# A change to a kernel

A Trainium2 kernel in raw Bass. Each change is traced through the code before it is run; then its result is given, and at the end why.

## The inputs

The reference program's inputs, by name, type and shape:

~~~text
L0_attn_x: float32 [2, 1024, 256]
L0_attn_Wqk: float32 [256, 256]
L0_attn_bqk: float32 [256]
L0_attn_Wv: float32 [256, 256]
L0_attn_bv: float32 [256]
L0_attn_Wu: float32 [256, 256]
L0_attn_bu: float32 [256]
L0_attn_Wo: float32 [256, 256]
L0_attn_bo: float32 [256]
L0_attn_ln_g: float32 [256]
L0_attn_ln_b: float32 [256]
L0_ffn_gate_w: float32 [8, 256]
L0_ffn_w1: float32 [8, 512, 256]
L0_ffn_w2: float32 [8, 256, 512]
L0_ffn_w3: float32 [8, 512, 256]
~~~

## The kernel

This version passes the check below. Parts that the changes do not touch are left out, as marked.

~~~python
import math
from contextlib import ExitStack
import concourse.bass as bass
from concourse import mybir
F32 = mybir.dt.float32
F16 = mybir.dt.float16
I32 = mybir.dt.int32
ALU = mybir.AluOpType
ACT = mybir.ActivationFunctionType
AX = mybir.AxisListType
P = 128
D = 256
KD = D // P
TOKENS = 2048
BATCHES = 2
TT = TOKENS // P
TB = TT // BATCHES
NP = TT // 2
HD = 16
E = 8
I = 512
IC = I // P
TOPK = 2
ST = TOPK * TOKENS // P + E - 1
PADS = ST - TOPK * TOKENS // P
WCOLS = 2 * KD * I + IC * D
W1, W3, W2 = 0, KD * I, 2 * KD * I
ROW = D + 2
AC = E + 4 * D
GATE, WU, WQ, WO = 0, E, E + D, E + 3 * D
SCALE = 64.0
K_SCALE = SCALE
V_SCALE = 2.0 * SCALE
KV_SCALE = 1.0 / K_SCALE
EPS = 1e-5
BIG = 1e30
CH = 4
XM = CH + (TT - CH) // 2
DVE_TURNED = (5, 9, 13)
DVE_LO = 13
POOL_COLS = W2 * 3 // 4
NEWTON = 3
ROUTE_WORDS = 3 * TT * E + 2 * TOPK * TT * E + 6 * TT + TOPK * TT + E * TT + 5 * E + E * E \
    + ST * (E - 1) + ST + PADS * E + PADS
RSQRT_OPS = 2 + 3 * NEWTON
def build(nc, x, wattn, wexp, params, bias_rows, out):
    ctx = ExitStack()
    with ctx:
        def sb(name, shape, dt=F32):
            return ctx.enter_context(nc.sbuf_tensor(name, shape, dt))
        def psum(name):
            return ctx.enter_context(nc.psum_tensor(name, [P, 512], F32))
        def sem(name):
            return ctx.enter_context(nc.semaphore(name))
        def view(base, start, shape, dt=F32):
            n = 1
            for s in shape:
                n *= s
            words = n if dt != F16 else n // 2
            v = base[:, start:start + words]
            if dt != F32:
                v = v.bitcast(dt)
            if len(shape) == 2:
                v = v.rearrange("p (a b) -> p a b", b=shape[1])
            if len(shape) == 3:
                v = v.rearrange("p (a b c) -> p a b c", b=shape[1], c=shape[2])
            return v
        regions = sb("regions", [P, (E + 2) * WCOLS])
        w16 = regions[:, 0:E * WCOLS].bitcast(F16).rearrange("p (e h c) -> p e h c", e=E, h=2)
        attn32 = view(regions, 9 * WCOLS, [KD * AC])
        wa16 = sb("wa16", [P, 2, KD * AC], F16)
        area = sb("area", [P, TT * D])
        xrow = sb("xrow", [P, TT, ROW])
        xT = sb("xT", [P, TT, 2 * KD, P], F16)
        uT = xT[:, :, :, :].rearrange("p t c i -> p (t c i)").bitcast(F32)
        kT = sb("kT", [P, TT, 2 * KD, P], F16)
        xn32 = kT[:, :, :, :].rearrange("p t c i -> p (t c i)").bitcast(F32).rearrange("p (t d) -> p t d", d=D)
        padrow = sb("padrow", [P, ROW])
        qv_bias = sb("qv_bias", [2, 2 * D])
        qv_bias32 = sb("qv_bias32", [2, 2 * D])
        qv_bias16 = sb("qv_bias16", [2, 2 * D], F16)
        row_no = sb("row_no", [2, 1])
        o_bias = sb("o_bias", [P, D])
        par = sb("par", [P, 3, KD])
        ident = sb("ident", [P, P], F16)
        strict = sb("strict", [P, P], F16)
        ones = sb("ones", [P, P], F16)
        kv_mask = sb("kv_mask", [P, P])
        rev = sb("rev", [P, E])
        before = sb("before", [P, E, E])
# ... lines 91 to 94 left out
        mv = sb("mv", [P, TT, 2])
        rstd = sb("rstd", [P, TT])
        m16 = sb("m16", [P, TT, E], F16)
        slot = sb("slot", [P, TOPK, TT], I32)
        gap_in = sb("gap_in", [P, TT])
        gate2 = sb("gate2", [P, TT])
        warm = sb("warm", [P, 1])
        padslot = sb("padslot", [P, PADS], I32)
        tile_expert = sb("tile_expert", [P, ST], I32)
        kv16 = sb("kv16", [P, BATCHES, 2, KD * P], F16)
        kvm = sb("kvm", [P, KD, P])
        log_scale = sb("log_scale", [P, 1])
        newton = sb("newton", [P, 2, TT])
        shift = sb("shift", [P, TT])
        kv32 = [view(area, 512 * r, [2 * D]) for r in range(CH)]
        krow = view(area, 2048, [CH, 2 * D], F16)
        n32 = view(area, 512, [2, D])
        n16 = view(area, 1024, [2, 2 * D], F16)
        yT = view(area, 1536, [KD, 2 * P])
        z32 = view(area, 2048, [KD * 2 * P])
        z16 = view(area, 2560, [2, KD * 2 * P], F16)
        fin = view(area, 3072, [2, D])
        stats2 = view(area, 3584, [2, 6])
        mv2 = view(area, 3600, [2, 2])
        rstd2 = view(area, 3608, [2])
        stage = regions[:, E * WCOLS:(E + 2) * WCOLS]
        xg = [view(stage, 256 * r, [2 * KD, P], F16) for r in range(4)]
        meta = [view(stage, 1024 + 4 * r, [2]) for r in range(4)]
        s32 = [view(stage, 1040 + 512 * r, [I]) for r in range(2)]
        h32 = [view(stage, 2064 + 512 * r, [I]) for r in range(2)]
        h16 = [view(stage, 3088 + 512 * r, [2, I], F16) for r in range(2)]
        ysb = [view(stage, 4112 + 256 * r, [D]) for r in range(2)]
        hT = [view(stage, 4624 + 512 * r, [2 * IC, P], F16) for r in range(2)]
        bank = [psum(f"bank{i}") for i in range(8)]
        ps_gate, ps_route, ps_total = bank[0], bank[1], bank[4]
        ps_qv, ps_kv = bank[2:4] + bank[6:8], bank[4:6]
        ps_x, ps_u = ps_qv, bank[0:2]
        ps_a, ps_b = bank[0:2], bank[2:4]
        ps_y = bank[4:6]
        ps_c0, ps_c1 = bank[6], bank[7]
        slots = nc.dram_tensor("slots", [ST * P, ROW], F32, kind="Internal").ap()
        x_first = sem("x_first")
        x_mid = sem("x_mid")
# ... lines 138 to 142 left out
        consts_ready = sem("consts_ready")
# ... lines 144 to 171 left out
        mask_ready = sem("mask_ready")
        totals_done = sem("totals_done")
        ranks_done = sem("ranks_done")
        gate_ready = sem("gate_ready")
        slot_ready = sem("slot_ready")
        scattered1 = [sem(f"scattered1_{g}") for g in range(TT // CH)]
        pads_scattered = sem("pads_scattered")
        gate2_placed = sem("gate2_placed")
        scattered2 = sem("scattered2")
        base_written = sem("base_written")
        qv_done = sem("qv_done")
        exps_ready = sem("exps_ready")
        kv32_ready = sem("kv32_ready")
        kh_ready = sem("kh_ready")
        kl_ready = sem("kl_ready")
        kT_done = sem("kT_done")
        kv_mm = sem("kv_mm")
        kvm_ready = sem("kvm_ready")
        kv_hi = sem("kv_hi")
# ... lines 191 to 193 left out
        hT_done = [sem(f"hT_done{r}") for r in range(2)]
        a_done = sem("a_done")
        b_done = sem("b_done")
        s_ready = sem("s_ready")
        h_ready = sem("h_ready")
        hh_ready = sem("hh_ready")
        hl_ready = sem("hl_ready")
        y_done = sem("y_done")
        y_ready = sem("y_ready")
        y_added = sem("y_added")
        u_done = sem("u_done")
        uT_ready = sem("uT_ready")
        gates_ready = sem("gates_ready")
        o_done = sem("o_done")
        c_stats = sem("c_stats")
        c_mv = sem("c_mv")
        c_rstd = sem("c_rstd")
        n_ready = sem("n_ready")
        nh_ready = sem("nh_ready")
# ... lines 213 to 218 left out
        f_done = sem("f_done")
        fin_ready = sem("fin_ready")
        fin_added = sem("fin_added")
        held = sem("held")
        def wait(eng, semaphore, value):
            if not (isinstance(value, int) and value <= 0):
                eng.wait_ge(semaphore, value)
        def is_first(s):
            return isinstance(s, int) and s == 0
        def hold(eng, semaphore, value):
            eng.wait_ge(semaphore, value)
            eng.sem_inc(held, 1)
        x_tiles = x.rearrange("(t p) d -> p t d", p=P)
        out_pairs = out[0:TOKENS, :].rearrange("(i j p) d -> p i j d", j=2, p=P)
        slot_tiles = slots.rearrange("(s p) c -> p s c", p=P)
        slots16 = slots.bitcast(F16).rearrange("(s p) c -> s p c", p=P)
        xrow16 = xrow[:, :, 0:D].bitcast(F16)
        STEPS = [(2, NP // BATCHES + 1, 0), (NP // BATCHES + 1, NP + 1, 1)]
        TAIL = range(4 * (NP + 1), ST)
        block = ctx.enter_context(nc.Block())
        @block.sync
        def _(sp):
            sp.dma_start(view(area, 0, [CH, D]), x_tiles[:, 0:CH, :]).then_inc(x_first, 16)
            sp.dma_start(qv_bias[:], bias_rows[0:2 * D].partition_broadcast(2)).then_inc(qv_bias_loaded, 16)
            sp.dma_start(view(area, CH * D, [XM - CH, D]), x_tiles[:, CH:XM, :]).then_inc(x_mid, 16)
            sp.dma_start(view(area, XM * D, [TT - XM, D]), x_tiles[:, XM:TT, :]).then_inc(x_last, 16)
            sp.dma_start(attn32, wattn).then_inc(attn_loaded, 16)
            sp.dma_start(par[:], params).then_inc(bias_loaded, 16)
            sp.dma_start(o_bias[:], bias_rows[2 * D:3 * D].partition_broadcast(P)).then_inc(bias_loaded, 16)
            def load_expert(e):
                sp.dma_start(regions[:, (e + 2) * WCOLS:(e + 3) * WCOLS], wexp[e]).then_inc(raw_loaded[e], 16)
            for e in range(E - 1):
                load_expert(e)
            sp.wait_ge(attn_lo, 1 + KD)
            load_expert(E - 1)
            def transpose_k(g):
                sp.wait_ge(kl_ready, CH * (g + 1))
                sp.dma_start_transpose(kT[:, CH * g:CH * (g + 1), :, :].rearrange("p t c i -> p (t c) i"),
                                       krow[:, :, :].rearrange("p t d -> p (t d)")).then_inc(kT_done, 16)
            transpose_k(0)
            transpose_k(1)
            sp.dma_start(out[0:TOKENS, :], x).then_inc(base_written, 16)
            sp.wait_ge(consts_ready, 1)
            sp.dma_start(out[TOKENS:TOKENS + P, :], padrow[:, 0:D]).then_inc(base_written, 16)
            transpose_k(2)
            for g in range(TT // CH):
                sp.wait_ge(scattered1[g], 16 * CH)
            sp.wait_ge(pads_scattered, 16 * PADS)
            sp.wait_ge(scattered2, 16 * TT)
            sp.wait_ge(w_lo, E - 2)
            def load_x(t, r, first=False):
                if not first:
                    hold(sp, b_done, t - 3)
                sp.dma_start_transpose(
                    xg[r], slots16[bass.ds(t, 1), :, 0:2 * D].rearrange("a p c -> (a p) c")
                ).then_inc(xg_loaded[r], 16)
            def slot_step(t, r, first=False, more=True):
                r2 = r % 2
                hold(sp, hl_ready, t + 1)
                if not (first and r < 2):
                    hold(sp, y_done, t - 1)
                sp.dma_start_transpose(hT[r2], h16[r2][:, :, :].rearrange("p h i -> p (h i)")
                                       ).then_inc(hT_done[r2], 16)
                if more:
                    load_x(t + 3, (r + 3) % 4, first and r == 0)
                if not first:
                    hold(sp, y_added, 16 * (t - 3))
                sp.dma_start(meta[r], slot_tiles[:, bass.ds(t, 1), D:ROW].rearrange("p a c -> p (a c)")
                             ).then_inc(meta_loaded[r], 16)
            for r in range(3):
                load_x(r, r, True)
            transpose_k(3)
            for r in range(4):
                slot_step(r, r, first=True)
            with sp.Fori(1, NP + 1) as s:
                for r in range(4):
                    slot_step(4 * s + r, r)
            for t in TAIL:
                slot_step(t, t % 4, more=t + 3 < ST)
            sp.wait_ge(y_added, 16 * ST)
            sp.wait_ge(fin_added, 16 * NP)
        @block.gpsimd
        def _(pool):
            g = nc.gpsimd
            g.memset(ident[:], 0.0).then_inc(pool_const, 1)
            g.memset(strict[:], 1.0).then_inc(pool_const, 1)
            g.memset(kv_mask[:], KV_SCALE / (K_SCALE * V_SCALE)).then_inc(pool_const, 1)
            g.memset(before[:], 1.0).then_inc(pool_const, 1)
            g.memset(padrow[:], 0.0).then_inc(pool_const, 1)
            g.memset(ones[:], 1.0).then_inc(pool_const, 1)
            g.iota(rev[:], pattern=[[-1, E]], base=E, channel_multiplier=0,
                   allow_small_or_imprecise_dtypes=True).then_inc(pool_const, 1)
            g.iota(step128[:], pattern=[[P, TT]], base=0, channel_multiplier=0,
                   allow_small_or_imprecise_dtypes=True).then_inc(pool_const, 1)
            g.iota(tile_no[:], pattern=[[1, ST]], base=0, channel_multiplier=0,
                   allow_small_or_imprecise_dtypes=True).then_inc(pool_const, 1)
            g.iota(pad_no[:], pattern=[[P, PADS]], base=0, channel_multiplier=1,
                   allow_small_or_imprecise_dtypes=True).then_inc(pool_const, 1)
            g.iota(xrow[:, :, D:D + 1].bitcast(I32), pattern=[[P, TT], [0, 1]], base=0,
                   channel_multiplier=1).then_inc(pool_const, 1)
            g.iota(row_no[:], pattern=[[0, 1]], base=0, channel_multiplier=1,
                   allow_small_or_imprecise_dtypes=True).then_inc(pool_const, 1)
            pool.wait_ge(pool_const, 12)
            g.affine_select(out=ident[:], in_=ident[:], compare_op=ALU.not_equal, fill=1.0, base=0,
                            pattern=[[-1, P]], channel_multiplier=1).then_inc(pool_const, 1)
            g.affine_select(out=strict[:], in_=strict[:], compare_op=ALU.is_gt, fill=0.0, base=0,
                            pattern=[[1, P]], channel_multiplier=-1).then_inc(pool_const, 1)
            g.affine_select(out=before[:], in_=before[:], compare_op=ALU.is_gt, fill=0.0, base=0,
                            pattern=[[1, E], [-1, E]], channel_multiplier=0).then_inc(pool_const, 1)
            blocks = kv_mask[:, :].rearrange("p (g d) -> p g d", d=HD)
            g.affine_select(out=blocks, in_=blocks, compare_op=ALU.is_ge, fill=0.0, base=0,
                            pattern=[[-HD, P // HD], [0, HD]], channel_multiplier=1).then_inc(pool_const, 1)
            g.iota(padrow[:, D:D + 1].bitcast(I32), pattern=[[0, 1]], base=TOKENS,
                   channel_multiplier=1).then_inc(pool_const, 1)
            pool.wait_ge(pool_const, 17)
            g.affine_select(out=blocks, in_=blocks, compare_op=ALU.is_ge, fill=0.0, base=HD - 1,
                            pattern=[[HD, P // HD], [0, HD]], channel_multiplier=-1).then_inc(consts_ready, 1)
            pool.wait_ge(qv_bias_loaded, 16)
            g.tensor_scalar(qv_bias[:, 0:D], qv_bias[:, 0:D], SCALE, SCALE, ALU.mult, ALU.add
                            ).then_inc(bias_scaled, 1)
            g.tensor_scalar(qv_bias[:, D:2 * D], qv_bias[:, D:2 * D], SCALE, None, ALU.mult
                            ).then_inc(bias_scaled, 1)
            for t in range(DVE_LO):
                pool.wait_ge(xh_ready, t + 1)
                g.tensor_tensor(xrow16[:, t, D:2 * D], xn32[:, t, :], xrow16[:, t, 0:D],
                                ALU.subtract).then_inc(xl_ready, 1)
            pool.wait_ge(bias_hi, 1)
            g.tensor_scalar(qv_bias32[:], qv_bias16[:], row_no[:, 0:1], None, ALU.mult).then_inc(bias_lo, 1)
            pool.wait_ge(bias_lo, 1)
            g.tensor_tensor(qv_bias16[:], qv_bias[:], qv_bias32[:], ALU.subtract).then_inc(bias_lo, 1)
            pool.wait_ge(w_scaled, 1)
            g.tensor_tensor(w16[:, 0, 1, 0:POOL_COLS], regions[:, 2 * WCOLS:2 * WCOLS + POOL_COLS],
                            w16[:, 0, 0, 0:POOL_COLS], ALU.subtract).then_inc(w_lo_pool, 1)
            def scatter(index, row):
                return g.indirect_dma_start(slots, bass.IndirectOffsetOnAxis(ap=index, axis=0), row, None)
            pool.wait_ge(slot_ready, 1)
            pool.wait_ge(xl_ready, DVE_LO)
            pool.wait_ge(xl_dve, TT - DVE_LO)
            pool.wait_ge(gate_ready, 2)
            for t in range(TT):
                scatter(slot[:, 0, t:t + 1], xrow[:, t, :]).then_inc(scattered1[t // CH], 16)
            pool.wait_ge(slot_ready, 2)
            for c in range(PADS):
                scatter(padslot[:, c:c + 1], padrow[:]).then_inc(pads_scattered, 16)
            for c in range(TT // CH):
                pool.wait_ge(gate2_placed, c + 1)
                for t in range(CH * c, CH * (c + 1)):
                    scatter(slot[:, 1, t:t + 1], xrow[:, t, :]).then_inc(scattered2, 16)
            def add_expert(t, r, r2):
                hold(pool, y_ready, t + 1)
                g.indirect_dma_start(out, bass.IndirectOffsetOnAxis(ap=meta[r][:, 0:1].bitcast(I32), axis=0),
                                     ysb[r2], None, compute_op=ALU.add).then_inc(y_added, 16)
                pool.wait_ge(y_added, 16 * (t + 1))
            def add_attention(p):
                hold(pool, fin_ready, p + 1)
                g.dma_start(out_pairs[:, bass.ds(p, 1), :, :].rearrange("p a j d -> p (a j) d"), fin,
                            accum_op=ALU.add).then_inc(fin_added, 16)
                pool.wait_ge(fin_added, 16 * (p + 1))
            def step(s):
                add_expert(4 * s, 0, 0)
                add_expert(4 * s + 1, 1, 1)
                if not is_first(s):
                    add_attention(s - 1)
                add_expert(4 * s + 2, 2, 0)
                add_expert(4 * s + 3, 3, 1)
            pool.wait_ge(base_written, 32)
            step(0)
            step(1)
            for lo, hi, b in STEPS:
                with pool.Fori(lo, hi) as s:
                    step(s)
            for t in TAIL:
                add_expert(t, t % 4, t % 2)
        @block.scalar
        def _(act):
            a = nc.scalar
            act.wait_ge(log_scale_set, 1)
            a.activation(warm[:], log_scale[:], ACT.Exp).then_inc(warm_done, 1)
            act.wait_ge(bias_scaled, 2)
            a.activation(qv_bias16[:], qv_bias[:], ACT.Copy).then_inc(bias_hi, 1)
            def x_hi(t):
                act.wait_ge(xn_ready, t + 1)
                a.activation(xrow16[:, t, 0:D], xn32[:, t, :], ACT.Copy).then_inc(xh_ready, 1)
            def xT_out(t):
                act.wait_ge(x_turned, t + 1)
                a.activation(xT[:, t, :, :].rearrange("p c i -> p (c i)"), ps_x[t % CH][:],
                             ACT.Copy).then_inc(xT_act, 1)
            act.wait_ge(shift_ready, 1)
            for t in range(CH):
                a.activation(xn32[:, t, :], view(area, t * D, [D]), ACT.Identity, bias=shift[:, t:t + 1],
                             scale=rstd[:, t:t + 1]).then_inc(xn_ready, 1)
                x_hi(t)
            for t in range(CH):
                xT_out(t)
            act.wait_ge(attn_loaded, 16)
            a.activation(wa16[:, 0, :], attn32, ACT.Copy, scale=SCALE).then_inc(attn_hi, 1)
            x_hi(CH)
            x_hi(CH + 1)
# ... lines 417 to 423 left out
            def raw(e):
                return regions[:, (e + 2) * WCOLS:(e + 3) * WCOLS]
            def hi(e):
                act.wait_ge(raw_loaded[e], 16)
                a.activation(w16[:, e, 0, :], raw(e), ACT.Copy, scale=SCALE).then_inc(w_hi, 1)
            hi(0)
            act.wait_ge(w_hi, 1)
            part = raw(0)[:, 0:POOL_COLS]
            a.activation(part, part, ACT.Copy, scale=SCALE).then_inc(w_scaled, 1)
            act.wait_ge(gap_ready, 1)
            a.activation(gate2[:], gap_in[:], ACT.Exp, scale=1.0 / SCALE).then_inc(gexp_ready, 1)
# ... lines 435 to 446 left out
            def halves(i, tiles=range(CH)):
                if i > 0:
                    act.wait_ge(kT_done, 16 * i)
                for r in tiles:
                    t = CH * i + r
                    act.wait_ge(kv32_ready, 2 * (t + 1))
                    a.activation(krow[:, r, 0:D], kv32[r][:, 0:D], ACT.Copy, bias=-SCALE
                                 ).then_inc(kh_ready, 1)
                    a.activation(kv32[r][:, 0:D], kv32[r][:, 0:D], ACT.Copy, bias=-SCALE
                                 ).then_inc(kh_ready, 1)
            def kv_halves(b):
                act.wait_ge(kvm_ready, 2 * (b + 1))
                a.activation(kv16[:, b, 0, :], kvm[:, :, :].rearrange("p c d -> p (c d)"), ACT.Copy
                             ).then_inc(kv_hi, 1)
            def u_out(p):
                act.wait_ge(u_done, p + 1)
                if p == 0:
                    act.wait_ge(bias_loaded, 32)
                for c in range(KD):
                    a.activation(uT[:, (p * KD + c) * 2 * P:(p * KD + c + 1) * 2 * P],
                                 ps_u[p % 2][:, c * 2 * P:(c + 1) * 2 * P], ACT.Identity,
                                 bias=par[:, 0, c:c + 1], scale=1.0 / SCALE).then_inc(uT_ready, 1)
# ... lines 469 to 500 left out
            kv_halves(1)
            def silu(t, r2):
                act.wait_ge(a_done, t + 1)
                wait(act, h_ready, t - 1)
                a.activation(s32[r2], ps_a[r2][:], ACT.Silu, scale=1.0 / SCALE).then_inc(s_ready, 1)
            def h_hi(t, r2, visit2):
                act.wait_ge(h_ready, t + 1)
                wait(act, hT_done[r2], 16 * visit2)
                a.activation(h16[r2][:, 0, :], h32[r2], ACT.Copy).then_inc(hh_ready, 1)
            def y_out(t, r, r2, visit):
                act.wait_ge(y_done, t + 1)
                act.wait_ge(meta_loaded[r], 16 * (visit + 1))
                wait(act, y_added, 16 * (t - 1))
                a.activation(ysb[r2], ps_y[r2][:, 0:D], ACT.Copy, scale=meta[r][:, 1:2]
                             ).then_inc(y_ready, 1)
            def u_gates(p):
                pair = uT[:, bass.ds(p * KD * 2 * P, KD * 2 * P)]
                if is_first(p):
                    act.wait_ge(uT_ready, KD * NP)
                a.activation(pair, pair, ACT.Silu).then_inc(gates_ready, 1)
            def n_hi(p):
                act.wait_ge(n_ready, 2 * (p + 1))
                if is_first(p):
                    act.wait_ge(kT_done, 16 * (TT // CH))
                wait(act, nT_done, p)
                a.activation(n16[:, :, 0:D], n32, ACT.Copy).then_inc(nh_ready, 1)
            def y_norm(p):
                act.wait_ge(nT_done, p + 1)
                wait(act, z_ready, p)
                for c in range(KD):
                    a.activation(yT[:, c, :], ps_c0[:, c * 2 * P:(c + 1) * 2 * P], ACT.Identity,
                                 bias=par[:, 2, c:c + 1], scale=par[:, 1, c:c + 1]).then_inc(yT_ready, 1)
            def z_hi(p):
                act.wait_ge(z_ready, p + 1)
                wait(act, f_done, p)
                a.activation(z16[:, 0, :], z32, ACT.Copy).then_inc(zh_ready, 1)
            def step(s, b):
                t = 4 * s
                p = None if is_first(s) else s - 1
                silu(t, 0)
                h_hi(t, 0, 2 * s)
                if p is not None:
                    u_gates(p)
                    y_out(t - 2, 2, 0, s - 1)
                silu(t + 1, 1)
                if p is not None:
                    n_hi(p)
                h_hi(t + 1, 1, 2 * s)
                if p is not None:
                    y_out(t - 1, 3, 1, s - 1)
                silu(t + 2, 0)
                h_hi(t + 2, 0, 2 * s + 1)
                y_out(t, 0, 0, s)
                if p is not None:
                    y_norm(p)
                    z_hi(p)
                silu(t + 3, 1)
                h_hi(t + 3, 1, 2 * s + 1)
                y_out(t + 1, 1, 1, s)
# ... lines 560 to 572 left out
        def _(dve):
# ... lines 574 to 577 left out
                def link(instruction):
                    n[0] = n[0] + 1
                    instruction.then_inc(done, 1)
                    dve.wait_ge(done, n[0])
# ... lines 582 to 603 left out
            def rows(t0, n):
                for t in range(t0, t0 + n):
                    v.tensor_scalar(xn32[:, t, :], area[:, t * D:(t + 1) * D], rstd[:, t:t + 1], shift[:, t:t + 1],
                                    ALU.mult, ALU.add).then_inc(xn_ready, 1)
            def attn_part(chunks, c0, c1):
                def cols(u):
                    return u.rearrange("p (k c) -> p k c", c=AC)[:, chunks, c0:c1]
                v.scalar_tensor_tensor(cols(wa16[:, 1, :]), cols(attn32), SCALE, cols(wa16[:, 0, :]),
                                       ALU.mult, ALU.subtract).then_inc(attn_lo, 1)
            def x_lo_dve(t):
                dve.wait_ge(xh_ready, t + 1)
                v.tensor_tensor(xrow16[:, t, D:2 * D], xn32[:, t, :], xrow16[:, t, 0:D],
                                ALU.subtract).then_inc(xl_dve, 1)
            def xT_out_dve(t):
                dve.wait_ge(x_turned, t + 1)
                v.tensor_copy(xT[:, t, :, :].rearrange("p c i -> p (c i)"), ps_x[t % CH][:]
                              ).then_inc(xT_dve, 1)
# ... lines 621 to 633 left out
            def expert_lo(e):
                dve.wait_ge(w_hi, e + 1)
                v.scalar_tensor_tensor(w16[:, e, 1, :], regions[:, (e + 2) * WCOLS:(e + 3) * WCOLS], SCALE,
                                       w16[:, e, 0, :], ALU.mult, ALU.subtract).then_inc(w_lo, 1)
            def k_map(t):
                r = t % CH
                dve.wait_ge(exps_ready, 2 * t + 2)
                v.scalar_tensor_tensor(kv32[r][:, 0:D], kv32[r][:, 0:D], SCALE, ps_qv[r][:, 0:D],
                                       ALU.min, ALU.max).then_inc(kv32_ready, 1)
            def v_map(t):
                r = t % CH
                dve.wait_ge(exps_ready, 2 * t + 2)
                v.scalar_tensor_tensor(kv32[r][:, D:2 * D], kv32[r][:, D:2 * D], 1.0,
                                       ps_qv[r][:, D:2 * D], ALU.add, ALU.mult).then_inc(kv32_ready, 1)
            def kv_maps(i):
                for t in range(CH * i, CH * (i + 1)):
                    k_map(t)
                    v_map(t)
            at = [TT * D - ROUTE_WORDS]
            def tmp(shape):
                n = 1
                for s in shape:
                    n *= s
                at[0] += n
                return view(area, at[0] - n, shape)
            count = [0]
            def chain(instruction, meanwhile=None, t=0):
                count[0] += 1
                instruction.then_inc(route_step, 1)
                if meanwhile:
                    meanwhile(t)
                dve.wait_ge(route_step, count[0])
            sc2, pick, dest = [tmp([TT, E]) for _ in range(3)]
            hits, part = [tmp([TOPK, TT * E]) for _ in range(2)]
            hit1, hit2 = [hits[:, k, :].rearrange("p (t e) -> p t e", e=E) for k in range(TOPK)]
            first, second, i1, i2, gap, ge1 = [tmp([TT]) for _ in range(6)]
            slotf = tmp([TOPK, TT])
            over = tmp([E, TT])
            tiles, base, end, lower, freed = [tmp([E]) for _ in range(5)]
            sums = tmp([E, E])
            expf = tmp([ST, E - 1])
            expn = tmp([ST])
            padf = tmp([PADS, E])
            padn = tmp([PADS])
            def per_tile(u):
                return u.unsqueeze(2).broadcast_to([P, TT, E])
            def per_expert(u):
                return u.unsqueeze(1).broadcast_to([P, TT, E])
            dve.wait_ge(consts_ready, 1)
            dve.wait_ge(scores_done, TT)
            sc = ps_gate[:, 0:TT * E].rearrange("p (t e) -> p t e", e=E)
            chain(v.tensor_reduce(first, sc, AX.X, ALU.max))
# ... lines 686 to 690 left out
            chain(v.tensor_reduce(second, sc2, AX.X, ALU.max))
            v.tensor_tensor(gap_in[:], second, first, ALU.subtract).then_inc(gap_ready, 1)
            chain(v.tensor_tensor(hit2, sc2, per_tile(second), ALU.is_equal))
            chain(v.tensor_tensor(pick, hit2, per_expert(rev[:]), ALU.mult))
            chain(v.tensor_reduce(i2, pick, AX.X, ALU.max))
            chain(v.tensor_tensor(hit2, per_expert(rev[:]), per_tile(i2), ALU.is_equal))
            v.tensor_tensor(m16[:], hit1, hit2, ALU.add).then_inc(mask_ready, 1)
            def first_expert_rest(_):
                dve.wait_ge(w_hi, 1)
                v.scalar_tensor_tensor(w16[:, 0, 1, POOL_COLS:WCOLS],
                                       regions[:, 2 * WCOLS + POOL_COLS:3 * WCOLS], SCALE,
                                       w16[:, 0, 0, POOL_COLS:WCOLS], ALU.mult, ALU.subtract
                                       ).then_inc(w_lo_0, 1)
            dve.wait_ge(gexp_ready, 1)
            chain(v.tensor_scalar(ge1, gate2[:], SCALE, SCALE, ALU.mult, ALU.add))
            chain(v.reciprocal(gap, ge1))
            v.tensor_copy(xrow[:, :, D + 1:D + 2], gap.unsqueeze(2)).then_inc(gate_ready, 1)
            v.tensor_tensor(gate2[:], gate2[:], gap, ALU.mult).then_inc(gate_ready, 1)
            dve.wait_ge(totals_done, 1)
            total = ps_total[:, 0:E]
# ... lines 711 to 721 left out
            chain(v.tensor_reduce(slotf.rearrange("p k t -> p (k t)"),
                                  part.rearrange("p k (t e) -> p (k t) e", e=E), AX.X, ALU.add))
            v.tensor_copy(slot[:], slotf).then_inc(slot_ready, 1)
            chain(v.tensor_tensor(sums, before[:], total.unsqueeze(1).broadcast_to([P, E, E]), ALU.mult), k_map, 0)
            chain(v.tensor_reduce(lower, sums, AX.X, ALU.add), v_map, 0)
            chain(v.scalar_tensor_tensor(freed, base, float(P), lower, ALU.mult, ALU.subtract), k_map, 1)
            chain(v.tensor_tensor(padf, pad_no[:].unsqueeze(2).broadcast_to([P, PADS, E]),
                                  freed.unsqueeze(1).broadcast_to([P, PADS, E]), ALU.is_ge), v_map, 1)
            chain(v.tensor_tensor(padf, padf, total.unsqueeze(1).broadcast_to([P, PADS, E]), ALU.mult),
                  first_expert_rest)
            chain(v.tensor_reduce(padn, padf, AX.X, ALU.add))
            v.tensor_tensor(padslot[:], padn, pad_no[:], ALU.add).then_inc(slot_ready, 1)
            chain(v.tensor_tensor(end, base, tiles, ALU.add), k_map, 2)
            chain(v.tensor_tensor(expf, end[:, 0:E - 1].unsqueeze(1).broadcast_to([P, ST, E - 1]),
                                  tile_no[:].unsqueeze(2).broadcast_to([P, ST, E - 1]), ALU.is_le), v_map, 2)
            chain(v.tensor_reduce(expn, expf, AX.X, ALU.add), k_map, 3)
            v.tensor_copy(tile_expert[:], expn).then_inc(slot_ready, 1)
            def k_lo(i):
                for r in range(CH):
                    t = CH * i + r
                    dve.wait_ge(kh_ready, 2 * (t + 1))
                    v.tensor_tensor(krow[:, r, D:2 * D], kv32[r][:, 0:D], krow[:, r, 0:D],
                                    ALU.subtract).then_inc(kl_ready, 1)
            def kv_blocks(b):
                dve.wait_ge(kv_mm, TB * (b + 1))
                if b > 0:
                    dve.wait_ge(kv_ready, b)
                for c in range(KD):
                    v.tensor_tensor(kvm[:, c, :], ps_kv[c][:, 0:P], kv_mask[:], ALU.mult
                                    ).then_inc(kvm_ready, 1)
            def kv_lo(b):
                dve.wait_ge(kv_hi, b + 1)
                v.tensor_tensor(kv16[:, b, 1, :], kvm[:, :, :].rearrange("p c d -> p (c d)"),
                                kv16[:, b, 0, :], ALU.subtract).then_inc(kv_ready, 1)
            def second_gates(c):
                dve.wait_ge(scattered1[c], 16 * CH)
                v.tensor_copy(xrow[:, CH * c:CH * (c + 1), D + 1:D + 2],
                              gate2[:, CH * c:CH * (c + 1)].unsqueeze(2)).then_inc(gate2_placed, 1)
            v_map(3)
            expert_lo(1)
# ... lines 762 to 780 left out
            kv_lo(1)
            def h_mul(t, r2):
                dve.wait_ge(b_done, t + 1)
                dve.wait_ge(s_ready, t + 1)
                wait(dve, hh_ready, t - 1)
                v.scalar_tensor_tensor(h32[r2], ps_b[r2][:], 1.0 / SCALE, s32[r2],
                                       ALU.mult, ALU.mult).then_inc(h_ready, 1)
            def h_lo(t, r2):
                dve.wait_ge(hh_ready, t + 1)
                v.tensor_tensor(h16[r2][:, 1, :], h32[r2], h16[r2][:, 0, :], ALU.subtract
                                ).then_inc(hl_ready, 1)
            def center(p):
# ... lines 793 to 795 left out
                for j in range(2):
                    v.bn_stats(stats2[:, j, :], ps_c1[:, j * D:(j + 1) * D]).then_inc(c_stats, 1)
                for j in range(2):
                    hold(dve, c_stats, 2 * p + j + 1)
# ... lines 800 to 803 left out
                for j in range(2):
                    v.tensor_scalar(n32[:, j, :], ps_c1[:, j * D:(j + 1) * D], mv2[:, j, 0:1],
                                    rstd2[:, j:j + 1], ALU.subtract, ALU.mult).then_inc(n_ready, 1)
            def n_lo(p):
                dve.wait_ge(nh_ready, p + 1)
                v.tensor_tensor(n16[:, :, D:2 * D], n32, n16[:, :, 0:D], ALU.subtract
                                ).then_inc(nl_ready, 1)
            def z_mul(p):
                dve.wait_ge(yT_ready, 2 * (p + 1))
                dve.wait_ge(gates_ready, p + 1)
                v.tensor_tensor(z32, yT[:, :, :].rearrange("p c t -> p (c t)"),
                                uT[:, bass.ds(p * KD * 2 * P, KD * 2 * P)], ALU.mult).then_inc(z_ready, 1)
            def z_lo(p):
                dve.wait_ge(zh_ready, p + 1)
                v.tensor_tensor(z16[:, 1, :], z32, z16[:, 0, :], ALU.subtract).then_inc(zl_ready, 1)
            def finish(p):
                dve.wait_ge(f_done, p + 1)
                wait(dve, fin_added, 16 * p)
                v.scalar_tensor_tensor(fin, ps_c1[:, :].rearrange("p (j d) -> p j d", d=D), 1.0 / SCALE,
                                       o_bias[:].unsqueeze(1).broadcast_to([P, 2, D]),
                                       ALU.mult, ALU.add).then_inc(fin_ready, 1)
            def step(s, b):
                t = 4 * s
                p = None if is_first(s) else s - 1
                h_mul(t, 0)
                h_lo(t, 0)
                if p is not None:
                    center(p)
                h_mul(t + 1, 1)
                h_lo(t + 1, 1)
                if p is not None:
                    n_lo(p)
                h_mul(t + 2, 0)
                h_lo(t + 2, 0)
                if p is not None:
                    z_mul(p)
                    z_lo(p)
                h_mul(t + 3, 1)
                h_lo(t + 3, 1)
                if p is not None:
                    finish(p)
# ... lines 845 to 854 left out
        def _(pe):
            mm = nc.tensor.matmul
            PASSES = ((0, 0), (0, 1), (1, 0))
# ... lines 858 to 868 left out
            def wait_xT(t):
                if t in DVE_TURNED:
                    pe.wait_ge(xT_dve, DVE_TURNED.index(t) + 1)
                else:
                    pe.wait_ge(xT_act, t + 1 - sum(u < t for u in DVE_TURNED))
            def score(t):
                wait_xT(t)
                for k in range(KD):
                    for n, (w, d) in enumerate(PASSES):
                        last = mm(ps_gate[:, t * E:(t + 1) * E], xT[:, t, KD * d + k, :],
                                  wa16[:, w, k * AC + GATE:k * AC + GATE + E],
                                  start=(k == 0 and n == 0), stop=(k == KD - 1 and n == 2))
                last.then_inc(scores_done, 1)
# ... lines 882 to 890 left out
            def qv(t):
                r = t % CH
                wait(pe, kv32_ready, 2 * (t + 1 - CH))
                mm(ps_qv[r][:], ones[0:2, :], qv_bias16[:], start=True, stop=False)
                for k in range(KD):
                    for n, (w, d) in enumerate(PASSES):
                        last = mm(ps_qv[r][:], xT[:, t, KD * d + k, :],
                                  wa16[:, w, k * AC + WQ:k * AC + WQ + 2 * D],
                                  start=False, stop=(k == KD - 1 and n == 2))
                last.then_inc(qv_done, 1)
# ... lines 901 to 954 left out
            def expert_of(t):
                return pe.value_load(tile_expert[0:1, bass.ds(t, 1)], min_val=0, max_val=E - 1)
# ... lines 957 to 979 left out
            def q_kv(p, b):
                wait(pe, fin_ready, p)
                for j in range(2):
                    for c in range(KD):
                        for n, (w, d) in enumerate(PASSES):
                            last = mm(ps_c1[:, j * D + c * P:j * D + (c + 1) * P],
                                      kT[:, bass.ds(2 * p + j, 1), KD * d + c, :].rearrange("p a i -> p (a i)"),
                                      kv16[:, b, w, c * P:(c + 1) * P],
                                      start=(n == 0), stop=(n == 2))
                last.then_inc(o_done, 1)
            def turn(p):
                pe.wait_ge(nl_ready, p + 1)
                wait(pe, yT_ready, 2 * p)
                for c in range(KD):
                    for j in range(2):
                        for w in range(2):
                            last = mm(ps_c0[:, c * 2 * P + j * P:c * 2 * P + (j + 1) * P],
                                      n16[:, j, w * D + c * P:w * D + (c + 1) * P], ident[:],
                                      start=(w == 0), stop=(w == 1))
                last.then_inc(nT_done, 1)
# ... lines 1000 to 1010 left out
            def step(s, b):
                t = 4 * s
                p = None if is_first(s) else s - 1
                hidden(t, 0, 0, s)
                if p is not None:
                    down(t - 2, 0, 2 * s - 1)
                    if is_first(p):
                        pe.wait_ge(kT_done, 16 * (TT // CH))
                        pe.wait_ge(kv_ready, BATCHES)
                    q_kv(p, b)
                hidden(t + 1, 1, 1, s)
                if p is not None:
                    down(t - 1, 1, 2 * s - 1)
                hidden(t + 2, 2, 0, s)
                down(t, 0, 2 * s)
                if p is not None:
                    turn(p)
                hidden(t + 3, 3, 1, s)
                down(t + 1, 1, 2 * s)
                if p is not None:
                    project(p)
            pe.wait_ge(slot_ready, 3)
            pe.wait_ge(w_lo_pool, 1)
            pe.wait_ge(w_lo_0, 1)
            pe.wait_ge(w_lo, E - 1)
            pe.wait_ge(uT_ready, 2 * NP)
            step(0, 0)
            step(1, 0)
# ... lines 1039 to 1046 left out
def kernel(**inputs):
# ... lines 1048 to 1050 left out
    def get(name):
        return np.ascontiguousarray(inputs["L0_" + name])
# ... lines 1053 to 1056 left out
    def chunks(w):
        e, k, m = w.shape
        return w.reshape(e, k // P, P, m).transpose(0, 2, 1, 3).reshape(e, P, k // P * m)
    wexp = np.concatenate([chunks(get("ffn_w1").transpose(0, 2, 1)), chunks(get("ffn_w3").transpose(0, 2, 1)),
                           chunks(get("ffn_w2").transpose(0, 2, 1))], axis=2)
    params = np.stack([get(n).reshape(KD, P).T for n in ("attn_bu", "attn_ln_g", "attn_ln_b")], axis=1)
    bias_rows = np.concatenate([get("attn_bqk"), get("attn_bv"), get("attn_bo")])
    arrays = {"x": x.reshape(TOKENS, D), "wattn": wattn, "wexp": wexp, "params": params,
              "bias_rows": bias_rows}
    arrays = {n: np.ascontiguousarray(a) for n, a in arrays.items()}
    nc = bacc.Bacc("TRN2", target_bir_lowering=False, num_devices=1)
    args = [nc.dram_tensor(n, a.shape, mybir.dt.from_np(a.dtype), kind="ExternalInput").ap()
            for n, a in arrays.items()]
    out = nc.dram_tensor("out", (TOKENS + P, D), F32, kind="ExternalOutput").ap()
    build(nc, *args, out)
    r = run_bass_kernel_spmd(nc, [arrays], core_ids=[0])
    return r.results[0]["out"][0:TOKENS].reshape(shape)
~~~

## The check

Each version is built for the chip and then run in the instruction-level simulator with its race detector on. The run must end, and the outputs must be finite and agree with the reference within bounds. A version can fail by a data race, a semaphore race, a deadlock, NaN or inf, wrong values, a read of memory that it has not written, or a refusal by the build. The simulator fills memory that was never written with NaN and refuses most reads of bytes that still belong to an earlier tile.

## Change 1, to the kernel above

~~~diff
--- before.py
+++ after.py
@@ -41,7 +41,7 @@
 POOL_COLS = W2 * 3 // 4
 NEWTON = 3
 ROUTE_WORDS = 3 * TT * E + 2 * TOPK * TT * E + 6 * TT + TOPK * TT + E * TT + 5 * E + E * E \
-    + ST * (E - 1) + ST + PADS * E + PADS
+    + 2 * ST * (E - 1) + 3 * ST + PADS * E + PADS
 RSQRT_OPS = 2 + 3 * NEWTON
 def build(nc, x, wattn, wexp, params, bias_rows, out):
     ctx = ExitStack()
@@ -101,6 +101,8 @@
         warm = sb("warm", [P, 1])
         padslot = sb("padslot", [P, PADS], I32)
         tile_expert = sb("tile_expert", [P, ST], I32)
+        added_before = sb("added_before", [P, 2, ST], I32)
+        odd = sb("odd", [P, ST], I32)
         kv16 = sb("kv16", [P, BATCHES, 2, KD * P], F16)
         kvm = sb("kvm", [P, KD, P])
         log_scale = sb("log_scale", [P, 1])
@@ -113,7 +115,6 @@
         yT = view(area, 1536, [KD, 2 * P])
         z32 = view(area, 2048, [KD * 2 * P])
         z16 = view(area, 2560, [2, KD * 2 * P], F16)
-        fin = view(area, 3072, [2, D])
         stats2 = view(area, 3584, [2, 6])
         mv2 = view(area, 3600, [2, 2])
         rstd2 = view(area, 3608, [2])
@@ -123,8 +124,9 @@
         s32 = [view(stage, 1040 + 512 * r, [I]) for r in range(2)]
         h32 = [view(stage, 2064 + 512 * r, [I]) for r in range(2)]
         h16 = [view(stage, 3088 + 512 * r, [2, I], F16) for r in range(2)]
+        hT = [view(stage, 4624 + 512 * r, [2 * IC, P], F16) for r in range(2)]
         ysb = [view(stage, 4112 + 256 * r, [D]) for r in range(2)]
-        hT = [view(stage, 4624 + 512 * r, [2 * IC, P], F16) for r in range(2)]
+        ysb += [view(area, 3072 + 256 * r, [D]) for r in range(2)]
         bank = [psum(f"bank{i}") for i in range(8)]
         ps_gate, ps_route, ps_total = bank[0], bank[1], bank[4]
         ps_qv, ps_kv = bank[2:4] + bank[6:8], bank[4:6]
@@ -178,7 +180,6 @@
         pads_scattered = sem("pads_scattered")
         gate2_placed = sem("gate2_placed")
         scattered2 = sem("scattered2")
-        base_written = sem("base_written")
         qv_done = sem("qv_done")
         exps_ready = sem("exps_ready")
         kv32_ready = sem("kv32_ready")
@@ -200,7 +201,7 @@
         hl_ready = sem("hl_ready")
         y_done = sem("y_done")
         y_ready = sem("y_ready")
-        y_added = sem("y_added")
+        y_added = [sem(f"y_added{i}") for i in range(2)]
         u_done = sem("u_done")
         uT_ready = sem("uT_ready")
         gates_ready = sem("gates_ready")
@@ -225,6 +226,8 @@
                 eng.wait_ge(semaphore, value)
         def is_first(s):
             return isinstance(s, int) and s == 0
+        def fin(p):
+            return uT[:, bass.ds(p * KD * 2 * P, KD * 2 * P)]
         def hold(eng, semaphore, value):
             eng.wait_ge(semaphore, value)
             eng.sem_inc(held, 1)
@@ -257,9 +260,6 @@
                                        krow[:, :, :].rearrange("p t d -> p (t d)")).then_inc(kT_done, 16)
             transpose_k(0)
             transpose_k(1)
-            sp.dma_start(out[0:TOKENS, :], x).then_inc(base_written, 16)
-            sp.wait_ge(consts_ready, 1)
-            sp.dma_start(out[TOKENS:TOKENS + P, :], padrow[:, 0:D]).then_inc(base_written, 16)
             transpose_k(2)
             for g in range(TT // CH):
                 sp.wait_ge(scattered1[g], 16 * CH)
@@ -272,7 +272,7 @@
                 sp.dma_start_transpose(
                     xg[r], slots16[bass.ds(t, 1), :, 0:2 * D].rearrange("a p c -> (a p) c")
                 ).then_inc(xg_loaded[r], 16)
-            def slot_step(t, r, first=False, more=True):
+            def slot_step(t, visit2, r, first=False, more=True):
                 r2 = r % 2
                 hold(sp, hl_ready, t + 1)
                 if not (first and r < 2):
@@ -282,20 +282,21 @@
                 if more:
                     load_x(t + 3, (r + 3) % 4, first and r == 0)
                 if not first:
-                    hold(sp, y_added, 16 * (t - 3))
+                    hold(sp, y_added[r2], 16 * visit2)
                 sp.dma_start(meta[r], slot_tiles[:, bass.ds(t, 1), D:ROW].rearrange("p a c -> p (a c)")
                              ).then_inc(meta_loaded[r], 16)
             for r in range(3):
                 load_x(r, r, True)
             transpose_k(3)
             for r in range(4):
-                slot_step(r, r, first=True)
+                slot_step(r, r // 2, r, first=True)
             with sp.Fori(1, NP + 1) as s:
                 for r in range(4):
-                    slot_step(4 * s + r, r)
+                    slot_step(4 * s + r, 2 * s + r // 2, r)
             for t in TAIL:
-                slot_step(t, t % 4, more=t + 3 < ST)
-            sp.wait_ge(y_added, 16 * ST)
+                slot_step(t, t // 2, t % 4, more=t + 3 < ST)
+            for i in range(2):
+                sp.wait_ge(y_added[i], 16 * (1 + (ST + 1 - i) // 2))
             sp.wait_ge(fin_added, 16 * NP)
         @block.gpsimd
         def _(pool):
@@ -357,6 +358,9 @@
             pool.wait_ge(gate_ready, 2)
             for t in range(TT):
                 scatter(slot[:, 0, t:t + 1], xrow[:, t, :]).then_inc(scattered1[t // CH], 16)
+            g.dma_start(out[0:TOKENS, :].rearrange("(p t) d -> p (t d)", p=P),
+                        x.rearrange("(p t) d -> p (t d)", p=P)).then_inc(y_added[0], 16)
+            g.dma_start(out[TOKENS:TOKENS + P, :], padrow[:, 0:D]).then_inc(y_added[1], 16)
             pool.wait_ge(slot_ready, 2)
             for c in range(PADS):
                 scatter(padslot[:, c:c + 1], padrow[:]).then_inc(pads_scattered, 16)
@@ -364,31 +368,35 @@
                 pool.wait_ge(gate2_placed, c + 1)
                 for t in range(CH * c, CH * (c + 1)):
                     scatter(slot[:, 1, t:t + 1], xrow[:, t, :]).then_inc(scattered2, 16)
-            def add_expert(t, r, r2):
+            def added_first(t, i):
+                return pool.value_load(added_before[0:1, i, bass.ds(t, 1)], min_val=16, max_val=16 * (ST + 1))
+            def add_expert(t, visit2, r):
                 hold(pool, y_ready, t + 1)
+                for i in range(2):
+                    hold(pool, y_added[i], added_first(t, i))
+                hold(pool, y_added[r % 2], 16 * (1 + visit2))
                 g.indirect_dma_start(out, bass.IndirectOffsetOnAxis(ap=meta[r][:, 0:1].bitcast(I32), axis=0),
-                                     ysb[r2], None, compute_op=ALU.add).then_inc(y_added, 16)
-                pool.wait_ge(y_added, 16 * (t + 1))
-            def add_attention(p):
-                hold(pool, fin_ready, p + 1)
-                g.dma_start(out_pairs[:, bass.ds(p, 1), :, :].rearrange("p a j d -> p (a j) d"), fin,
-                            accum_op=ALU.add).then_inc(fin_added, 16)
-                pool.wait_ge(fin_added, 16 * (p + 1))
+                                     ysb[r], None, compute_op=ALU.add).then_inc(y_added[r % 2], 16)
+            def add_attention(p0, p1, n):
+                for i in range(2):
+                    pool.wait_ge(y_added[i], 16 * (1 + (n + 1 - i) // 2))
+                for p in range(p0, p1):
+                    pool.wait_ge(fin_ready, p + 1)
+                    g.dma_start(out_pairs[:, p, :, :], fin(p).rearrange("p (j d) -> p j d", d=D),
+                                accum_op=ALU.add).then_inc(fin_added, 16)
+                pool.wait_ge(fin_added, 16 * p1)
             def step(s):
-                add_expert(4 * s, 0, 0)
-                add_expert(4 * s + 1, 1, 1)
-                if not is_first(s):
-                    add_attention(s - 1)
-                add_expert(4 * s + 2, 2, 0)
-                add_expert(4 * s + 3, 3, 1)
-            pool.wait_ge(base_written, 32)
+                for r in range(4):
+                    add_expert(4 * s + r, 2 * s + r // 2, r)
+            pool.wait_ge(slot_ready, 3)
             step(0)
             step(1)
-            for lo, hi, b in STEPS:
+            for i, (lo, hi, b) in enumerate(STEPS):
                 with pool.Fori(lo, hi) as s:
                     step(s)
+                add_attention(i * NP // 2, (i + 1) * NP // 2, 4 * hi)
             for t in TAIL:
-                add_expert(t, t % 4, t % 2)
+                add_expert(t, t // 2, t % 4)
         @block.scalar
         def _(act):
             a = nc.scalar
@@ -510,8 +518,9 @@
             def y_out(t, r, r2, visit):
                 act.wait_ge(y_done, t + 1)
                 act.wait_ge(meta_loaded[r], 16 * (visit + 1))
-                wait(act, y_added, 16 * (t - 1))
-                a.activation(ysb[r2], ps_y[r2][:, 0:D], ACT.Copy, scale=meta[r][:, 1:2]
+                if not (isinstance(visit, int) and visit == 0):
+                    act.wait_ge(y_added[r2], 16 * (2 * visit + r // 2))
+                a.activation(ysb[r], ps_y[r2][:, 0:D], ACT.Copy, scale=meta[r][:, 1:2]
                              ).then_inc(y_ready, 1)
             def u_gates(p):
                 pair = uT[:, bass.ds(p * KD * 2 * P, KD * 2 * P)]
@@ -673,6 +682,8 @@
             sums = tmp([E, E])
             expf = tmp([ST, E - 1])
             expn = tmp([ST])
+            expb = tmp([ST, E - 1])
+            begun, begun8 = [tmp([ST]) for _ in range(2)]
             padf = tmp([PADS, E])
             padn = tmp([PADS])
             def per_tile(u):
@@ -735,7 +746,15 @@
             chain(v.tensor_tensor(expf, end[:, 0:E - 1].unsqueeze(1).broadcast_to([P, ST, E - 1]),
                                   tile_no[:].unsqueeze(2).broadcast_to([P, ST, E - 1]), ALU.is_le), v_map, 2)
             chain(v.tensor_reduce(expn, expf, AX.X, ALU.add), k_map, 3)
-            v.tensor_copy(tile_expert[:], expn).then_inc(slot_ready, 1)
+            chain(v.tensor_copy(tile_expert[:], expn))
+            chain(v.tensor_tensor(expb, expf, end[:, 0:E - 1].unsqueeze(1).broadcast_to([P, ST, E - 1]), ALU.mult))
+            chain(v.tensor_reduce(begun, expb, AX.X, ALU.max))
+            chain(v.tensor_copy(odd[:], begun))
+            chain(v.tensor_scalar(begun8, begun, 8.0, 16.0, ALU.mult, ALU.add))
+            chain(v.tensor_scalar(odd[:], odd[:], 1, None, ALU.bitwise_and))
+            chain(v.scalar_tensor_tensor(added_before[:, 0, :], odd[:], 8.0, begun8, ALU.mult, ALU.add))
+            v.scalar_tensor_tensor(added_before[:, 1, :], odd[:], -8.0, begun8, ALU.mult, ALU.add
+                                   ).then_inc(slot_ready, 1)
             def k_lo(i):
                 for r in range(CH):
                     t = CH * i + r
@@ -818,8 +837,8 @@
                 v.tensor_tensor(z16[:, 1, :], z32, z16[:, 0, :], ALU.subtract).then_inc(zl_ready, 1)
             def finish(p):
                 dve.wait_ge(f_done, p + 1)
-                wait(dve, fin_added, 16 * p)
-                v.scalar_tensor_tensor(fin, ps_c1[:, :].rearrange("p (j d) -> p j d", d=D), 1.0 / SCALE,
+                v.scalar_tensor_tensor(fin(p).rearrange("p (j d) -> p j d", d=D),
+                                       ps_c1[:, :].rearrange("p (j d) -> p j d", d=D), 1.0 / SCALE,
                                        o_bias[:].unsqueeze(1).broadcast_to([P, 2, D]),
                                        ALU.mult, ALU.add).then_inc(fin_ready, 1)
             def step(s, b):
~~~

### Trace

1. The diff in order.
- `ROUTE_WORDS` grows by one `[ST, E-1]` and two `[ST]` temporaries.
- New `added_before` (I32 [P,2,39]) and `odd`.
- `fin` leaves area words 3072..3583 and becomes a function over `uT` pairs. `ysb` goes from 2 to 4 buffers, the new two at area 3072 and 3328. `hT` is only moved.
- `base_written` goes. `y_added` becomes two semaphores, by tile parity.
- SP loses the base writes and its `consts_ready` wait. Its `meta` wait is now per parity, and so are its final waits.
- Pool issues the base writes, increments `y_added`, and loads wait values from `added_before`. Attention adds are batched after each loop.
- ACT `y_out` writes `ysb[r]` with a per-parity wait.
- DVE computes `added_before`, and its third `slot_ready` increment moves to the end. `finish` drops its `fin_added` wait.

2. Constants: TT=16, NP=8, ST=32+7=39, PADS=7, STEPS (2,5) and (5,9), TAIL 36..38.

3. Do the temporaries fit? `ROUTE_WORDS` = 384+512+96+32+128+40+64+546+117+56+7 = 1982, so they start at 4096-1982 = 2114 and end at 4096. `kv32[3]` ends at 2048, so it is clear. `krow` spans 2048..3071 and now covers `sc2`, `pick`, `dest`, `hits`, `part` and some of `first`..`i2`. ACT writes krow tile 0 only after `kv32_ready` reaches 2, from `k_map` and `v_map` attached to the `sums` and `lower` chains. Those follow `chain(v.tensor_reduce(slotf...` with its wait, so the last printed read of `part` is complete. What is live afterwards (`tiles` at 3266, `expf` at 3370, `padn` at 4089) lies above 3071. Lines 711 to 721 are left out, but their output `part` is consumed by that waited reduce. The layout holds.

4. Is the new `ysb` memory free? `ysb[2]`, `ysb[3]` cover 3072..3583. `y_out(2)` runs in ACT's step s=1, behind PE's `pe.wait_ge(slot_ready, 3)`. That increment is now the last routing instruction, after waited reads of `expf` and `sums`. `stats2` begins at 3584. There is no overlap.

5. Is `added_before` right? `begun` = max(end_e where end_e <= tile), the first tile of the current expert. For begun=5: odd=1, entry 0 = 16+40+8 = 64 (base plus even tiles 0,2,4), entry 1 = 48 (base plus 1,3). For begun=0 both are 16, so the base writes are awaited. The values fit the 16..640 bounds. Each dependent instruction follows a `chain` wait; Pool reads after `pool.wait_ge(slot_ready, 3)`. The AND is on I32 with an integer immediate, which is raw-bit arithmetic on VectorE.

6. Can a semaphore be met by different increments? `hold(pool, y_added[r % 2], 16 * (1 + visit2))`: t=0 waits 16, t=2 waits 32, t=38 waits 16*20 = 320. Each semaphore therefore has one add in flight, and each wait needs the full count. Finals: i=0 gives 16*(1+20)=336 with 20 even tiles; i=1 gives 16*(1+19)=320 with 19 odd ones. They agree.

7. Buffer reuse. `y_out(4)` has r=0, visit=1 and waits `y_added[0]` >= 32: base plus add 0, the previous user. `y_out(7)` waits `y_added[1]` >= 16*3 = 48: base, 1, 3. The SP `meta` wait gives the same number, 16*(t//2). Both the rows and the index are held until the add has landed.

8. Attention adds. `fin(p)` overwrites uT words 512p.. after `f_done`, which follows `z_mul(p)`'s read through z. No other pair is touched, so dropping `wait(dve, fin_added, ...)` loses nothing. After s=4 Pool waits 16*(1+10)=176 on both, exactly tiles 0..19, then `fin_ready` 4. DVE's step 4 finishes p=3 without waiting for Pool, and ACT's step 5 supplies y 18 and 19 before it needs add 20. The second batch uses n=36 and p=4..7. Out rows of different pairs are disjoint, and `fin_added` 16*p1 is awaited before the next expert add. No cycle shows; the interior of `project` is left out.

9. Removed waits. The base and pad-row writes complete to 16 each, and the first add waits for both. `padrow` is complete for Pool by `pool.wait_ge(pool_const, 17)`.

10. Which adds can now overlap? Tile t waits for t-2 and for everything before its expert's first tile. It does not wait for t-1 of the same expert. Real tokens of one expert are distinct, so are the rows distinct in every such pair? The pad rows need checking. `padrow`'s index is `base=TOKENS, channel_multiplier=1`, so each of the seven pad scatters carries rows 2048..2175 again.

11. Where do pads land? `padslot` = pad_no plus the totals of every expert whose `freed` is <= pad_no; past the last expert the slot is pad_no+4096. Slots number 39*128 = 4992 = 4096+896, so all are filled. Inside experts 0..6 pads are only in the last tile, and the next expert's tile waits for it. After expert 7's last real tile, remaining tiles are entirely pads.

12. What do those tiles wait for? `expf` uses `end[:, 0:E - 1]`, so expert 7's end is excluded, and the trailing tiles carry expert 7's `begun`. Example: 36 tiles used, tiles 36, 37, 38 all pads. Add 37 waits `y_added[1]` >= 16*19 = 304 (add 35), add 38 waits `y_added[0]` >= 320 (add 36). The `added_before` entries ask only for tiles before expert 7. Nothing asks for 37 before 38. `y_out(38)` waits `y_added[0]` >= 304 (through add 34), and the SP wait is the same. No other printed path carries add 37's completion into Pool.

13. Both adds name out rows 2048..2175, all 128 of them. The removed `pool.wait_ge(y_added, 16 * (t + 1))` had ordered them. The Trainium skill, on DMA, states that an accumulate reads its destination and writes it later with nothing holding the bytes, even from the same ring, and that the earlier semaphore must be awaited. So these are two unordered read-modify-writes of DRAM.

14. Does it depend on data? With 37 or fewer tiles used there are two all-pad tiles. With 38 used, expert 7's partial last tile and tile 38 normally share pad rows. Only 39 used tiles avoids it, which needs all 896 pads inside partial tiles, 112 per expert on average. Values are safe: pad rows have zero gate, and the kernel returns only `[0:TOKENS]`.

15. Weighing: counts, buffers and values hold. The single fault is unordered accumulates to the pad rows by neighbouring tiles of the last expert's tail. It should be reported as a data race on `out`, provided the detector resolves indirect rows in DRAM; the many unordered scatters into `slots` show that it cannot be treating each one as the whole tensor. If those rows go unresolved, the version would pass.

Verdict before the run: it fails with a data race (chance of passing: 38 in 100).

### Result

The version failed with a data race.

~~~text
RaceCondition: Single-core race (core 0)
READ(out) without proper synchronization with prior op WRITE(out) that updates y_added0 to 320, but this READ only waited on y_added0 >= 304. Both are SDMA packets (numbered per (queue, engine) ring, over the whole run, in the order their producers registered them): prior is packet #85 on SWDGE queue 0 (qPoolDynamic) engine 0; current is packet #86 on SWDGE queue 0 (qPoolDynamic) engine 0: same ring (engine 0), but no packet from #85 up to (not including) #86 carries DMB, and a bit on the later packet itself orders nothing before it. Remedy: DMB on the earlier packet (or one between them) if t [cut]
Prior Instruction I-1094 :  PL DMACopy out=[dt.float32@out_set:[[256, 2176], [1, 256]]] in=[dt.float32@regions_set+28688:[[30720, 128], [1, 256]], dt.int32@regions_set+25600:[[30720, 128], [1, 1]], R[Pool_last_index_1092]] queue=qPoolDynamic mode=Copy oob_is_err=True cce_op=AluOpType.add single_packet=False ant_dge_precooked=False  update:S[y_added0]+=16
Current Instruction I-1123 :  PL DMACopy out=[dt.float32@out_set:[[256, 2176], [1, 256]]] in=[dt.float32@regions_set+28944:[[30720, 128], [1, 256]], dt.int32@regions_set+25604:[[30720, 128], [1, 1]], R[Pool_last_index_1121]] queue=qPoolDynamic mode=Copy oob_is_err=True cce_op=AluOpType.add single_packet=False ant_dge_precooked=False  update:S[y_added1]+=16
~~~

## Trying a fix

Steps 10 to 13 found it. The prior add is tile 36 (`ysb[0]`, raising `y_added0` to 320); the current is tile 37 (`ysb[1]`), ordered only through 304. A repair must order tail adds; raising `begun` from tile 32 covers the loop and `TAIL`.

~~~diff
--- before.py
+++ after.py
@@ -750,4 +750,5 @@
             chain(v.tensor_tensor(expb, expf, end[:, 0:E - 1].unsqueeze(1).broadcast_to([P, ST, E - 1]), ALU.mult))
             chain(v.tensor_reduce(begun, expb, AX.X, ALU.max))
+            chain(v.tensor_copy(begun[:, ST - PADS:ST], tile_no[:, ST - PADS:ST]))
             chain(v.tensor_copy(odd[:], begun))
             chain(v.tensor_scalar(begun8, begun, 8.0, 16.0, ALU.mult, ALU.add))
~~~

At least 32 tiles are always used, so every unordered pad overlap ends in a tile from 32 on. There `begun` now equals the tile number: tile 37 waits for 320 and 304, tile 38 for 320 and 320, all raised by adds already issued. No space is added, and `chain` orders the copy. The risks are the left-out declaration of `tile_no`, likely F32 `[P, ST]`, and a later fault that tile 37's race hid; both look small. Chance of passing: 88 in 100.

The patched version passed the check.

The run confirms that ordering tiles 32 to 38 ends the report, with outputs in bounds; it was not run on a chip. `added_first` then makes each of them wait for its predecessor, a real order, so the patch cures the fault. It orders more than needed: full tiles of one expert from 32 on lose their overlap, though only tiles at or past the last expert's end need the raised `begun`. Earlier tiles keep theirs. The try's "A repair must order tail adds" is too strong: pad rows with distinct destinations in the tail tiles would remove the overlap too.

## Why change 1 failed

The Trainium skill's DMA page gives the rule: an accumulate reads its destination and writes it later, so another access to the same bytes has to wait for the first one's semaphore. Before change 1, `pool.wait_ge(y_added, 16 * (t + 1))` supplied that wait for the repeated pad rows.

By the code, though, pads add zero (gate 0) to rows dropped by `[0:TOKENS]`, so returned values would survive on a chip; not run.

The trace in hindsight. The forecast was right. Steps 10 to 13 decided it. The trace's example pair was 37 and 38; the run reported the pair before it, by the same mechanism. Step 14 is false in "Only 39 used tiles avoids it": with 38 used, the race is also absent when expert 7's last tile is full or expert 7 has no tile. Step 12's `y_out(38)` value assumes visit 9 in a call whose lines are left out, and step 8 leans on the left-out `project`. The doubt in step 15, whether indirect rows are resolved, is settled by the patched version, which passes although adds of one expert before tile 32 are still unordered.

To carry over. When a wait after every accumulating DMA is relaxed to per-group waits, check that padding and trailing tiles, not only real rows, name distinct destinations within each group that may overlap, or that the adds which repeat a destination are still ordered by a wait.
